# A change to a kernel

A Trainium2 kernel in raw Bass for eight cores. Each change is traced through the code before it is run; then its result is given, and at the end why.

## The inputs

The reference program's inputs, by name, type and shape, before any split over the cores:

~~~text
L0_attn_hidden_states: float32 [8, 2048, 1024]
L0_attn_Wq: float32 [256, 1024]
L0_attn_Wk: float32 [256, 1024]
L0_attn_Wv: float32 [1024, 1024]
L0_attn_Wo: float32 [1024, 1024]
L0_attn_g_weight: float32 [64]
L0_ffn_W1: float32 [4096, 1024]
L0_ffn_b1: float32 [4096]
L0_ffn_W2: float32 [1024, 4096]
L0_ffn_b2: float32 [1024]
~~~

## The kernel

This version passes the check below. Parts that the changes do not touch are left out, as marked.

~~~python
import contextlib
import math
import numpy as np
import concourse.bass as bass
import concourse.mybir as mybir
from concourse.bass_utils import run_bass_kernel_spmd
F32 = mybir.dt.float32
BF16 = mybir.dt.bfloat16
AF = mybir.ActivationFunctionType
ALU = mybir.AluOpType
AX = mybir.AxisListType.X
T = 2048
D = 1024
E = 64
FF = 4096
NT = 16
KD = 8
NI = 32
NJ = 32
SC = 1.0 / math.sqrt(32.0)
BI = 4.0 / math.sqrt(32.0)
KB = 1024
SBUF_BASE = 16512
EMPTIED_BY = {"q": "D", "k": "D", "v": "A", "kx": "A", "qfa": "A", "qfb": "A",
              "qf1": "AD", "th": "D", "wo0": "D", "wo1": "D"}
TH_SLOT = 28
N_SETUP = 29
def unit_table():
    order = [("q", 0), ("k", 0), ("v", 0), ("kx", 0), ("qfa", 0), ("qfb", 0),
             ("qf1", 0)]
    for i in range(NI):
        if i + 1 < NI:
            order += [("v", i + 1), ("kx", i + 1), ("qfa", i + 1),
                      ("qfb", i + 1), ("qf1", i + 1)]
        if i % 4 == 2 and i // 4 < 7:
            order += [("q", i // 4 + 1), ("k", i // 4 + 1)]
        if i == TH_SLOT:
            order += [("th", 0)]
        if i >= 18:
            order += [("wo0", i - 2), ("wo1", i - 2)]
    order += [("wo0", 30), ("wo1", 30), ("wo0", 31), ("wo1", 31)]
    return order
UNITS = unit_table()
UID = {u: n for n, u in enumerate(UNITS)}
A_DONE = []
D_DONE = []
# ... lines 47 to 49 left out
LOADS = [("a1", n) for n in range(16)] + [("t1", n) for n in range(3)]
# ... lines 51 to 54 left out
LOADS += [("t2", n) for n in range(3, 16)]
LID = {x: n for n, x in enumerate(LOADS)}
STG = [n % 2 for n in range(len(LOADS))]
STG[LID[("t2", 14)]] = 1
STG[LID[("t2", 15)]] = 1
ORD = [STG[:n + 1].count(STG[n]) for n in range(len(LOADS))]
A1_SLOTS = [6, 8, 10, 12, 14] + list(range(16, 27))
def updates(i):
    return i + 1 if i < 15 else i
def pair_of(g):
    if g < 4:
        return ("SS", "ST")[g % 2]
    return ("Y", "W", "SS", "ST")[g % 4]
def build_program():
    nc = bass.Bass("TRN2", target_bir_lowering=False)
    x_d = nc.dram_tensor("x", [T, D], F32, kind="ExternalInput").ap()
    wqk_d = nc.dram_tensor("wqk", [2, 128, KD, 256], F32, kind="ExternalInput").ap()
    wv_d = nc.dram_tensor("wv", [2, 128, KD, 512], F32, kind="ExternalInput").ap()
    wo_d = nc.dram_tensor("wo", [128, KD, D], F32, kind="ExternalInput").ap()
    g_d = nc.dram_tensor("g128", [128, 1], F32, kind="ExternalInput").ap()
    w1_d = nc.dram_tensor("w1r", [16, 128, 2048], F32, kind="ExternalInput").ap()
    b1_d = nc.dram_tensor("b1r", [128, 32], F32, kind="ExternalInput").ap()
    w2_d = nc.dram_tensor("w2r", [16, 128, 2048], F32, kind="ExternalInput").ap()
    b2_d = nc.dram_tensor("b2r", [1, D], F32, kind="ExternalInput").ap()
    out_d = nc.dram_tensor("out", [T, D], F32, kind="ExternalOutput").ap()
    res_scr = nc.dram_tensor("res_scr", [T, D], F32, kind="Internal").ap()
    def at(name, shape, dt, off_kb):
        return nc.alloc_sbuf_tensor_at(name, shape, dt,
                                       offset=SBUF_BASE + int(off_kb * KB))
    xnT = at("xnT", [128, NT, KD, 128], BF16, 0)
# ... lines 85 to 95 left out
    res = at("res", [128, 2, 512], F32, 32)
    osb = at("osb", [128, 2, 512], F32, 36)
    xre = at("xre", [128, 2, D], F32, 60)
    rst = at("rst", [128, 2, D], F32, 68)
    wqk = at("wqk_sb", [128, 2, KD, 256], BF16, 76)
    wv = at("wv_sb", [128, 2, KD, 512], BF16, 84)
    xr = at("xr", [128, 3, D], F32, 100)
    xn_tm = at("xn_tm", [128, 2, D], BF16, 112)
    wo = at("wo_sb", [128, KD, D], BF16, 100)
    yT = at("yT", [128, NT, KD, 128], BF16, 116)
    qblk = at("qblk", [128, 2, 8, 512], BF16, 148)
    qT = at("qT", [128, 2, 512], BF16, 164)
    kT = at("kT", [128, 2, 512], BF16, 166)
    v = at("v", [128, 2, 512], BF16, 168)
    kx = at("kx", [128, 2, 8, 64], BF16, 170)
    kf0 = at("kf0", [128, 2, 8, 8, 16], BF16, 172)
    kf1 = at("kf1", [128, 2, 2, 128], BF16, 176)
    qf0 = at("qf0", [128, 2, 8, 128], BF16, 177)
    qf1 = at("qf1", [128, 2, 2, 128], BF16, 181)
    Am = at("Am", [128, 2, 8, 128], BF16, 182)
    st0 = at("st0", [128, 2, 512], BF16, 186)
# ... lines 117 to 119 left out
    L0 = at("L0", [128, 8, 8, 16], BF16, 194)
    L1 = at("L1", [128, 2, 128], BF16, 196)
    KX = at("KX", [128, 8, 64], BF16, 196.5)
    tril = at("tril", [128, 128], BF16, 197.5)
    tril05 = at("tril05", [128, 128], BF16, 197.75)
    tio = at("tio", [128, 8, 16], F32, 198)
    Ix = at("Ix", [128, 8, 25], BF16, 198.5)
    Bh = at("Bh", [128, 8], F32, 199)
    mio = at("mio", [128, 2, 4], F32, 199.25)
    mtmp = at("mtmp", [128, 4], F32, 199.5)
    m1 = at("m1", [128, 4], F32, 199.75)
    C_G, C_EPS, C_BI, C_Z, C_O = 0, 1, 2, 3, 4
    C_S1, C_S2, C_TH, C_T1, C_T1N, C_T2, C_T2N = 5, 6, 7, 8, 9, 10, 11
    C_A1, C_A2 = 16, 32
    C_B1 = 48
    C_ST = 80
    C_MV = 104
    C_SD = 108
    C_RC = 110
    C_SS = 112
    C_SR = 128
    C_RI = 144
    C_ONES = 256
    def cc(col, n=1):
        return consts[:, col:col + n]
    nc.const_aps.register(F32, 0.0, cc(C_Z))
    nc.const_aps.register(F32, 1.0, cc(C_O))
    pSS = nc.alloc_psum_tensor("pSS", [128, 1024], F32)
    pST = nc.alloc_psum_tensor("pST", [128, 1024], F32)
    pY = nc.alloc_psum_tensor("pY", [128, 1024], F32)
    pW = nc.alloc_psum_tensor("pW", [128, 1024], F32)
    PAIR = {"SS": pSS, "ST": pST, "Y": pY, "W": pW}
    def out_bank(n):
        t = (pY, pY, pW, pW, pSS, pSS, pST, pST)[n % 8]
        return t[:, 512 * (n % 2):512 * (n % 2) + 512]
    def work_bank(u):
        return pW[:, 512 * (u % 2):512 * (u % 2) + 512]
    ctx = contextlib.ExitStack()
    def S(name):
        return ctx.enter_context(nc.semaphore(name))
    class Ring:
        def __init__(self, name, k):
            self.s = [S(f"{name}{n}") for n in range(k)]
        def inc(self, dma, i):
            dma.then_inc(self.s[i % len(self.s)], 16)
        def wait_done(self, e, i):
            e.wait_ge(self.s[i % len(self.s)], 16 * (i // len(self.s) + 1))
    dC = S("dC"); dB2 = S("dB2"); dX = Ring("dX", 3); dXT = Ring("dXT", 2)
    dQK = [S("dQK0"), S("dQK1")]; dV = [S("dV0"), S("dV1")]; dWO = S("dWO")
    dQB = S("dQB"); dYT = Ring("dYT", 2); dXR = Ring("dXR", 2)
    dRS = Ring("dRS", 2); dRL = Ring("dRL", 2); dO = Ring("dO", 2)
    dL = [S("dL0"), S("dL1")]
    sIO = S("sIO"); sSU = S("sSU")
    sLB = S("sLB"); sLA = S("sLA"); sLS = S("sLS"); sLR = S("sLR"); sXN = S("sXN")
    pS = S("pS"); pWU = S("pWU"); pYD = S("pYD"); pU = S("pU"); pH = S("pH")
    pTH = S("pTH"); pO = S("pO")
    aSQ = S("aSQ"); aW = S("aW"); aYS = S("aYS"); aRS = S("aRS"); aS0 = S("aS0")
    sA1 = S("sA1"); sA2 = S("sA2"); aG = S("aG")
    dMK = S("dMK"); dW = S("dW"); dKF = S("dKF"); dRD = S("dRD"); dRC = S("dRC")
    dNM = S("dNM"); dS1 = S("dS1"); sTR = S("sTR"); sTH = S("sTH"); sTC = S("sTC")
    sWOG = S("sWOG"); sT1 = S("sT1"); sT2 = S("sT2"); sTA = S("sTA")
    dRB = S("dRB"); dOE = S("dOE")
    def load_done(e, key):
        n = LID[key]
        e.wait_ge(dL[STG[n]], 16 * ORD[n])
    def unit_filled(e, key):
        e.wait_ge(pWU, UID[key] + 1)
    def unit_emptied(e, u):
        kind = UNITS[u][0]
        if "A" in EMPTIED_BY[kind]:
            e.wait_ge(aW, A_DONE[u])
        if "D" in EMPTIED_BY[kind]:
            e.wait_ge(dW, D_DONE[u])
    def ln_tiles(i):
        if i == 0:
            return (5, 6)
        if i <= 9:
            return (i + 6,)
        return ()
    def sync_stream(e):
        e.dma_start(out=cc(C_G), in_=g_d).then_inc(dC, 16)
        e.dma_start(out=consts[:, C_B1:C_B1 + 32], in_=b1_d).then_inc(dC, 16)
        for t in range(3):
            dX.inc(e.dma_start(out=xr[:, t, :], in_=x_d[t * 128:(t + 1) * 128, :]), t)
        def xn_out(t):
            e.wait_ge(sXN, t + 1)
            if t >= 2:
                dXT.wait_done(e, t - 2)
            dXT.inc(e.dma_start(
                out=xnT[:, t, :, :],
                in_=xn_tm[:, t % 2, :].rearrange("p (b i) -> p b i", b=KD, i=128),
                transpose=True), t)
            if t + 3 < NT:
                dX.inc(e.dma_start(out=xr[:, t % 3, :],
                                   in_=x_d[(t + 3) * 128:(t + 4) * 128, :]), t + 3)
        def q_blocks(B):
            e.wait_ge(dW, D_DONE[UID[("q", B)]])
            for h in range(8):
                e.dma_start(out=qblk[16 * h:16 * h + 16, B % 2, h, :],
                            in_=qT[16 * h:16 * h + 16, B % 2, :]).then_inc(dQB, 16)
        def y_out(i):
            e.wait_ge(dNM, i + 1)
            if i >= 2:
                dYT.wait_done(e, i - 2)
            dYT.inc(e.dma_start(
                out=yT[:, i % 16, 4 * (i // 16):4 * (i // 16) + 4, :],
                in_=ytm[:, i % 2, :].rearrange("p (b i) -> p b i", b=4, i=128),
                transpose=True), i)
        def x_again(c):
            if c >= 2:
                e.wait_ge(dW, D_DONE[UID[("wo1", 16 + c - 2)]])
            dXR.inc(e.dma_start(out=xre[:, c % 2, :],
                                in_=x_d[c * 128:(c + 1) * 128, :]), c)
        def res_out(c):
            e.wait_ge(dW, D_DONE[UID[("wo1", 16 + c)]])
            dRS.inc(e.dma_start(out=res_scr[c * 128:(c + 1) * 128, :],
                                in_=rst[:, c % 2, :]), c)
        for t in range(4):
            xn_out(t)
        q_blocks(0)
        xn_out(4)
        for i in range(NI):
            if i >= 1:
                y_out(i - 1)
            for t in ln_tiles(i):
                xn_out(t)
            if i % 4 == 2 and i // 4 < 7:
                q_blocks(i // 4 + 1)
            if i == 16:
                x_again(0)
# ... lines 250 to 256 left out
        def res_in(n):
            t, dh = (n % 16), n // 16
            if n >= 2:
                e.wait_ge(dOE, n - 1)
            dRL.inc(e.dma_start(out=res[:, n % 2, :],
                                in_=res_scr[t * 128:(t + 1) * 128,
                                            dh * 512:(dh + 1) * 512]), n)
        def final_out(n):
            t, dh = (n % 16), n // 16
            e.wait_ge(dOE, n + 1)
            dO.inc(e.dma_start(out=out_d[t * 128:(t + 1) * 128,
                                         dh * 512:(dh + 1) * 512],
                               in_=osb[:, n % 2, :]), n)
# ... lines 270 to 280 left out
    def gp_stream(e):
        e.dma_start(out=wqk[:, 0, :, :], in_=wqk_d[0]).then_inc(dQK[0], 16)
        e.iota(tio[:].rearrange("p a b -> p (a b)"), [[1, 128]], base=0,
               channel_multiplier=-1,
               allow_small_or_imprecise_dtypes=True).then_inc(sIO, 1)
        e.iota(mio[:, 0, :], [[-8, 4]], base=0, channel_multiplier=1,
               allow_small_or_imprecise_dtypes=True).then_inc(sIO, 1)
        e.iota(mio[:, 1, :], [[-16, 4]], base=-64, channel_multiplier=1,
               allow_small_or_imprecise_dtypes=True).then_inc(sIO, 1)
        e.dma_start(out=wv[:, 0, :, :], in_=wv_d[0]).then_inc(dV[0], 16)
        e.dma_start(out=wqk[:, 1, :, :], in_=wqk_d[1]).then_inc(dQK[1], 16)
        e.dma_start(out=wv[:, 1, :, :], in_=wv_d[1]).then_inc(dV[1], 16)
        e.dma_start(out=b2bc[:], in_=b2_d.broadcast_to([128, D])).then_inc(dB2, 16)
        for n, (kind, u) in enumerate(LOADS):
            if kind == "a1" and u == 6:
                e.wait_ge(sXN, NT)
                dXT.wait_done(e, NT - 2)
                dXT.wait_done(e, NT - 1)
                e.dma_start(out=wo[:], in_=wo_d).then_inc(dWO, 16)
            before = [m for m in range(n) if STG[m] == STG[n]]
            if before:
                was, wu = LOADS[before[-1]]
                done = {"a1": sA1, "a2": sA2, "t1": sT1, "t2": sT2}[was]
                e.wait_ge(done, wu + 1)
            src = w1_d[u] if kind in ("a1", "t1") else w2_d[u]
            e.dma_start(out=stg[:, STG[n], :], in_=src).then_inc(dL[STG[n]], 16)
    def vec_stream(e):
        su = [0]
        def pub(ins):
            su[0] += 1
            ins.then_inc(sSU, 1)
        def fence():
            e.wait_ge(sSU, su[0])
        pub(e.memset(cc(C_EPS), 1e-5))
        pub(e.memset(cc(C_BI), BI))
        pub(e.memset(cc(C_Z), 0.0))
        pub(e.memset(cc(C_O), 1.0))
        pub(e.memset(consts[:, C_ONES:C_ONES + 128], 1.0))
        pub(e.memset(qblk[:].rearrange("p a h t -> p (a h t)").bitcast(F32), 0.0))
        pub(e.memset(L1[:], 0.0))
        pub(e.memset(kf1[:], 0.0))
        pub(e.memset(qf1[32:64], 0.0))
        pub(e.memset(m1[:], 0.0))
        fence()
        pub(e.memset(kf1[:, :, :, 32:33], 1.0))
        pub(e.memset(qf1[32:33], 1.0))
        pub(e.memset(m1[32:33], 1.0))
        e.wait_ge(sIO, 3)
        t2 = tio[:].rearrange("p a b -> p (a b)")
        pub(e.tensor_single_scalar(tril[:], t2, 0.0, ALU.is_ge))
        pub(e.tensor_scalar(tril05[:], t2, 0.0, 0.5, ALU.is_ge, ALU.mult))
        pub(e.tensor_single_scalar(Ix[:, :, 0:16], tio[:], 0.0, ALU.is_equal))
        pub(e.tensor_single_scalar(Ix[:, :, 16:25], tio[:, :, 0:9], 0.0,
                                   ALU.is_equal))
        pub(e.tensor_scalar(mtmp[0:32], mio[0:32, 0, :], 0.0, 1.0 / 32, ALU.is_ge,
                            ALU.mult))
        pub(e.tensor_scalar(mtmp[64:128], mio[64:128, 1, :], 0.0, 0.25, ALU.is_ge,
                            ALU.mult))
        fence()
        pub(e.scalar_tensor_tensor(m1[0:32], mio[0:32, 0, :], 7.0, mtmp[0:32],
                                   ALU.is_le, ALU.mult))
        pub(e.scalar_tensor_tensor(m1[64:128], mio[64:128, 1, :], 15.0, mtmp[64:128],
                                   ALU.is_le, ALU.mult))
# ... lines 344 to 358 left out
        pub(e.tensor_copy(
            bass.AP(L1[:].tensor, L1[:].offset + 64,
                    [list(L1[:].ap[0]), [128, 2], [16, 4], [1, 16]]),
            bass.AP(Ix[:].tensor, Ix[:].offset,
                    [list(Ix[:].ap[0]), [100, 2], [25, 4], [1, 16]])))
        pub(e.tensor_copy(KX[:, :, 0:24], Ix[:, :, 0:24]))
        pub(e.tensor_copy(KX[:, :, 24:48], Ix[:, :, 1:25]))
        fence()
        pub(e.scalar_tensor_tensor(KX[:, :, 48:64], Ix[:, :, 0:16], 2.0,
                                   Bh[:].unsqueeze(2).broadcast_to([128, 8, 16]),
                                   ALU.mult, ALU.subtract))
        assert su[0] == N_SETUP
        def ln_a(t):
            dX.wait_done(e, t)
            s6 = C_ST + 12 * (t % 2)
            e.bn_stats(cc(s6, 6), xr[:, t % 3, 0:512]).then_inc(sLB, 1)
            e.bn_stats(cc(s6 + 6, 6), xr[:, t % 3, 512:1024]).then_inc(sLB, 1)
            e.wait_ge(sLB, 2 * t + 2)
            e.bn_aggr(cc(C_MV + 2 * (t % 2), 2), cc(s6, 12)).then_inc(sLA, 1)
        def ln_b(t):
            e.wait_ge(sLS, t + 1)
            e.reciprocal(cc(C_RC + t % 2), cc(C_SD + t % 2)).then_inc(sLR, 1)
            if t >= 2:
                dXT.wait_done(e, t - 2)
            e.wait_ge(sLR, t + 1)
            e.tensor_scalar(xn_tm[:, t % 2, :], xr[:, t % 3, :],
                            cc(C_MV + 2 * (t % 2)), cc(C_RC + t % 2),
                            ALU.subtract, ALU.mult).then_inc(sXN, 1)
        def empty_qk(kind, B):
            u = UID[(kind, B)]
            unit_filled(e, (kind, B))
            dst = qT if kind == "q" else kT
            e.tensor_copy(dst[:, B % 2, :], work_bank(u)).then_inc(dW, 1)
        def features_k(i):
            b = i % 2
            e.wait_ge(aW, A_DONE[UID[("kx", i)]])
            k16 = kx[:, b, :, 0:16]
            p0 = list(k16.ap[0])
            e.tensor_tensor(kf0[:, b, :, 0, :], k16, kx[:, b, :, 48:64], ALU.mult)
            e.tensor_tensor(
                kf0[:, b, :, 2:8:2, :],
# ... lines 400 to 414 left out
            e.tensor_copy(
                bass.AP(o1.tensor, o1.offset + 64, [q1, [128, 2], [16, 4], [1, 16]]),
                bass.AP(k16.tensor, k16.offset, [p0, [256, 2], [64, 4], [1, 16]])
            ).then_inc(dKF, 1)
        def raw_q(i):
            u = UID[("qf1", i)]
            unit_filled(e, ("qf1", i))
            e.tensor_copy(qf1[64:128, i % 2, :, :],
                          work_bank(u)[64:128, 0:256].rearrange(
                              "p (g f) -> p g f", g=2, f=128)).then_inc(dW, 1)
        def rms_and_scale(i):
            b = i % 2
            e.wait_ge(aRS, i + 1)
            ri = cc(C_RI + 8 * b, 8)
            e.reciprocal(ri, cc(C_SR + 8 * b, 8)).then_inc(dRC, 1)
            if i >= 2:
                dYT.wait_done(e, i - 2)
            e.wait_ge(dRC, i + 1)
            e.tensor_tensor(
                ytm[:, b, :].rearrange("p (h f) -> p h f", h=8, f=E),
                pY[:, 512 * b:512 * b + 512].rearrange("p (h f) -> p h f", h=8, f=E),
                ri.unsqueeze(2).broadcast_to([128, 8, E]), ALU.mult).then_inc(dNM, 1)
        def empty_wo(i):
            c = i - 16
            for dh in range(2):
                key = (f"wo{dh}", i)
                unit_filled(e, key)
                if dh == 0:
                    dXR.wait_done(e, c)
                    if c >= 2:
                        dRS.wait_done(e, c - 2)
                sl = slice(dh * 512, dh * 512 + 512)
                e.tensor_tensor(rst[:, c % 2, sl], work_bank(UID[key]),
                                xre[:, c % 2, sl], ALU.add).then_inc(dW, 1)
        def threshold(src, n, col):
            e.tensor_scalar(cc(C_TH), src, 1.0 / (FF * D), 1e-8, ALU.mult,
                            ALU.max).then_inc(sTH, 1)
            e.wait_ge(sTH, n + 1)
            e.tensor_scalar(cc(col), cc(C_TH), 0.5, None, ALU.mult).then_inc(sTC, 1)
            e.tensor_scalar(cc(col + 1), cc(C_TH), -0.5, None,
                            ALU.mult).then_inc(sTC, 1)
            e.wait_ge(sTC, 2 * n + 2)
        tern = [0]
        def ternary(dst, key, col, done):
            load_done(e, key)
            src = stg[:, STG[LID[key]], :]
            e.tensor_single_scalar(dst, src, cc(col + 1), ALU.is_lt).then_inc(sTA, 1)
            tern[0] += 1
            e.wait_ge(sTA, tern[0])
            e.scalar_tensor_tensor(dst, src, cc(col), dst, ALU.is_gt,
                                   ALU.subtract).then_inc(done, 1)
        def ternary1(u):
            if u >= 3:
                e.wait_ge(pH, 4 * (u - 2))
            s = (2 * u) % 6
            ternary(w1t[:, s:s + 2, :, :].rearrange("p s k f -> p (s k f)"),
                    ("t1", u), C_T1, sT1)
        def ternary2(u):
            if u == 0:
                for c in (14, 15):
                    dRS.wait_done(e, c)
            if u >= 4:
                e.wait_ge(pH, {4: 56, 5: 60}.get(u, 64))
            if u == 15:
                e.wait_ge(pO, 16)
            ternary(w2t[u][:].rearrange("p j f -> p (j f)"), ("t2", u), C_T2, sT2)
        ln_a(0)
        ln_a(1)
        ln_b(0)
        ln_b(1)
        ln_a(2)
        ln_a(3)
        ln_b(2)
        ln_b(3)
        empty_qk("q", 0)
        empty_qk("k", 0)
        ln_a(4)
        ln_b(4)
        features_k(0)
        raw_q(0)
        for i in range(NI):
            B = i // 4
            b = i % 2
            e.wait_ge(aSQ, i + 1)
            e.tensor_tensor(Am[:, b, :, :], Am[:, b, :, :],
                            tril[:].unsqueeze(1).broadcast_to([128, 8, 128]),
                            ALU.mult).then_inc(dMK, 1)
            for t in ln_tiles(i):
                ln_a(t)
# ... lines 504 to 509 left out
            if i + 1 < NI:
                raw_q(i + 1)
            e.wait_ge(aYS, i + 1)
            e.tensor_reduce(cc(C_SS + 8 * b, 8),
                            ysq[:, b, :].rearrange("p (h f) -> p h f", h=8, f=E),
                            AX, ALU.add).then_inc(dRD, 1)
            if i % 16 < 15:
                e.wait_ge(pU, updates(i))
                e.tensor_tensor(
                    st1[:, (i + 1) % 2, :, :].rearrange("p g (j f) -> p g j f",
                                                        j=4, f=E),
                    pST[:, 512:1024].rearrange("p (g j f) -> p g j f", g=2, j=4, f=E),
                    m1[:].unsqueeze(1).unsqueeze(3).broadcast_to([128, 2, 4, E]),
                    ALU.mult).then_inc(dS1, 1)
            if i % 4 == 2 and B < 7:
                empty_qk("q", B + 1)
                empty_qk("k", B + 1)
            if i == 14:
                e.wait_ge(dWO, 16)
                e.wait_ge(dC, 32)
                for k in range(KD):
                    e.tensor_scalar(wo[:, k, :], wo[:, k, :], cc(C_G), None,
                                    ALU.mult).then_inc(sWOG, 1)
            if i == TH_SLOT - 1:
                e.wait_ge(sA1, 16)
                e.tensor_reduce(cc(C_S1), cc(C_A1, 16), AX, ALU.add).then_inc(sTR, 1)
            if i == TH_SLOT:
                unit_filled(e, ("th", 0))
                th = work_bank(UID[("th", 0)])[:, 0:1]
                e.tensor_copy(cc(C_S1), th).then_inc(dW, 1)
                e.wait_ge(dW, D_DONE[UID[("th", 0)]])
                threshold(cc(C_S1), 0, C_T1)
            if i >= 18:
# ... lines 543 to 555 left out
        e.tensor_reduce(cc(C_S2), cc(C_A2, 16), AX, ALU.add).then_inc(sTR, 1)
        e.wait_ge(pTH, 1)
        threshold(pY[:, 0:1], 1, C_T2)
        ternary1(12)
# ... lines 560 to 565 left out
        for u in range(3, 15):
            ternary2(u)
        e.wait_ge(dB2, 16)
        for n in range(32):
            dh = n // 16
# ... lines 571 to 573 left out
            e.tensor_tensor(res[:, n % 2, :], res[:, n % 2, :],
                            b2bc[:, dh * 512:dh * 512 + 512], ALU.add).then_inc(dRB, 1)
            e.wait_ge(pO, n + 1)
            if n >= 2:
                dO.wait_done(e, n - 2)
            e.wait_ge(dRB, n + 1)
            e.tensor_tensor(osb[:, n % 2, :], out_bank(n), res[:, n % 2, :],
                            ALU.add).then_inc(dOE, 1)
    def sca_stream(e):
        e.wait_ge(sSU, 4)
        def ln_sqrt(t):
            e.wait_ge(sLA, t + 1)
            e.activation(cc(C_SD + t % 2), cc(C_MV + 2 * (t % 2) + 1), AF.Sqrt,
                         bias=cc(C_EPS)).then_inc(sLS, 1)
        def empty_v(i):
            unit_filled(e, ("v", i))
            e.copy(v[:, i % 2, :], work_bank(UID[("v", i)])).then_inc(aW, 1)
        def empty_kx(i):
            unit_filled(e, ("kx", i))
            e.copy(kx[:, i % 2, :, :].rearrange("p h f -> p (h f)"),
                   work_bank(UID[("kx", i)])).then_inc(aW, 1)
        def features_q(i, half):
            key = (("qfa", "qfb")[half], i)
            unit_filled(e, key)
            e.activation(
                qf0[:, i % 2, 4 * half:4 * half + 4, :].rearrange("p h f -> p (h f)"),
                work_bank(UID[key]), AF.Square).then_inc(aW, 1)
        def features_q1(i):
            unit_filled(e, ("qf1", i))
            e.activation(
                qf1[0:32, i % 2, :, :].rearrange("p g f -> p (g f)"),
                work_bank(UID[("qf1", i)])[0:32, 0:256], AF.Square).then_inc(aW, 1)
        def rms_sqrt(i):
            e.wait_ge(dRD, i + 1)
            e.activation(cc(C_SR + 8 * (i % 2), 8), cc(C_SS + 8 * (i % 2), 8), AF.Sqrt,
                         scale=1.0 / E, bias=cc(C_EPS)).then_inc(aRS, 1)
        def abs_sum(key, col, done):
            load_done(e, key)
            buf = stg[:, STG[LID[key]], :]
            e.activation(buf, buf, AF.Abs, accum_out=cc(col)).then_inc(done, 1)
        for t in range(4):
            ln_sqrt(t)
        empty_v(0)
        ln_sqrt(4)
        empty_kx(0)
        features_q(0, 0)
        features_q(0, 1)
        features_q1(0)
        for i in range(NI):
            b = i % 2
            e.wait_ge(pS, i + 1)
            e.activation(Am[:, b, :, :].rearrange("p h f -> p (h f)"), pSS[:],
                         AF.Square, bias=cc(C_BI), scale=SC).then_inc(aSQ, 1)
            if i >= 1:
                rms_sqrt(i - 1)
# ... lines 629 to 637 left out
            e.activation(ysq[:, b, :], pY[:, 512 * b:512 * b + 512],
                         AF.Square).then_inc(aYS, 1)
            if i % 16 < 15:
                e.wait_ge(pU, updates(i))
                e.mul(st0[:, (i + 1) % 2, :], pST[:, 0:512], 1.0 / 32).then_inc(aS0, 1)
            if i + 1 < NI:
                features_q1(i + 1)
# ... lines 645 to 647 left out
        rms_sqrt(31)
        e.wait_ge(dC, 32)
        for j in range(NJ):
            for p in range(2):
# ... lines 652 to 657 left out
    def ten_stream(e):
        def free_bank(u):
            if u >= 2:
                unit_emptied(e, u - 2)
        def proj_qk(kind, B):
            u = UID[(kind, B)]
            hf, b = B // 4, B % 4
            free_bank(u)
            if kind == "q":
                e.wait_ge(dQK[hf], 16)
                for t in range(4 * b, 4 * b + 4):
                    dXT.wait_done(e, t)
            o = 0 if kind == "q" else 128
            for kd in range(KD):
                mm = e.matmul(work_bank(u), wqk[:, hf, kd, o:o + 128],
                              xnT[:, 4 * b:4 * b + 4, kd, :],
                              start=(kd == 0), stop=(kd == KD - 1))
            mm.then_inc(pWU, 1)
        def proj_v(i):
            u = UID[("v", i)]
            hf, c = i // 16, i % 16
            free_bank(u)
            e.wait_ge(dV[hf], 16)
            dXT.wait_done(e, c)
            for kd in range(KD):
                mm = e.matmul(work_bank(u), xnT[:, c, kd, :], wv[:, hf, kd, :],
                              start=(kd == 0), stop=(kd == KD - 1))
            mm.then_inc(pWU, 1)
        def spread_k(i):
            u = UID[("kx", i)]
            B, c4 = i // 4, i % 4
            free_bank(u)
            e.wait_ge(dW, D_DONE[UID[("k", B)]])
            e.matmul(work_bank(u), kT[:, B % 2, 128 * c4:128 * c4 + 128],
                     KX[:].rearrange("p h f -> p (h f)"),
                     start=True, stop=True).then_inc(pWU, 1)
        def spread_q(i, half):
            key = (("qfa", "qfb")[half], i)
            u = UID[key]
            B, c4 = i // 4, i % 4
            free_bank(u)
            e.wait_ge(dW, D_DONE[UID[("q", B)]])
            for h in range(4):
                mm = e.matmul(work_bank(u)[:, 128 * h:128 * h + 128],
                              L0[:, 4 * half + h, :, :].rearrange("p o i -> p (o i)"),
                              qT[:, B % 2, 128 * c4:128 * c4 + 128],
                              start=True, stop=True)
            mm.then_inc(pWU, 1)
        def spread_q1(i):
            u = UID[("qf1", i)]
            B, c4 = i // 4, i % 4
            free_bank(u)
            for g in range(2):
                mm = e.matmul(work_bank(u)[:, 128 * g:128 * g + 128], L1[:, g, :],
                              qT[:, B % 2, 128 * c4:128 * c4 + 128],
                              start=True, stop=True)
            mm.then_inc(pWU, 1)
        def scores(i):
            B, c4 = i // 4, i % 4
            if c4 == 0:
                e.wait_ge(dQB, 128 * (B + 1))
                e.wait_ge(dW, D_DONE[UID[("k", B)]])
            if i >= 1:
                e.wait_ge(aSQ, i)
            for n in range(2):
                mm = e.matmul(pSS[:, 512 * n:512 * n + 512],
                              kT[:, B % 2, 128 * c4:128 * c4 + 128],
                              qblk[:, B % 2, 4 * n:4 * n + 4,
                                   128 * c4:128 * c4 + 128],
                              start=True, stop=True)
            mm.then_inc(pS, 1)
        def y_before(i):
            b = i % 2
# ... lines 731 to 738 left out
            unit_emptied(e, UID[("qf1", i)])
            e.wait_ge(aS0, updates(i - 1))
            e.wait_ge(dS1, updates(i - 1))
            for g in range(2):
# ... lines 743 to 749 left out
        def y_within(i):
            b = i % 2
            yb = pY[:, 512 * b:512 * b + 512]
            e.wait_ge(dMK, i + 1)
            for h in range(8):
                mm = e.matmul(yb[:, E * h:E * h + E], Am[:, b, h, :],
                              v[:, b, E * h:E * h + E], start=False, stop=True,
                              skip_group_check=True)
            mm.then_inc(pYD, 1)
        def update(i):
            b = i % 2
            first = i % 16 == 0
            e.wait_ge(dKF, i + 1)
            for h in range(8):
                e.matmul(pST[:, E * h:E * h + E],
# ... lines 765 to 767 left out
            for g in range(2):
                mm = e.matmul(pST[:, 512 + 256 * g:768 + 256 * g], kf1[:, b, g, :],
                              v[:, b, 256 * g:256 * g + 256],
                              start=(first and g == 0), stop=True,
                              skip_group_check=True)
            mm.then_inc(pU, 1)
        def proj_out(i, dh):
            u = UID[(f"wo{dh}", i)]
            c = i - 16
            free_bank(u)
            if dh == 0:
                dYT.wait_done(e, i)
                e.wait_ge(sWOG, KD)
            for k in range(KD):
                mm = e.matmul(work_bank(u), yT[:, c, k, :],
                              wo[:, k, 512 * dh:512 * dh + 512],
                              start=(k == 0), stop=(k == KD - 1))
            mm.then_inc(pWU, 1)
        proj_qk("q", 0)
        proj_qk("k", 0)
        proj_v(0)
        e.wait_ge(sSU, N_SETUP)
        spread_k(0)
        spread_q(0, 0)
        spread_q(0, 1)
        spread_q1(0)
        for i in range(NI):
# ... lines 795 to 812 left out
            if i == TH_SLOT:
# ... lines 814 to 816 left out
                e.matmul(work_bank(u)[:, 0:1], consts[:, C_ONES:C_ONES + 128],
                         cc(C_S1), start=True, stop=True).then_inc(pWU, 1)
            if i >= 18:
                proj_out(i - 2, 0)
                proj_out(i - 2, 1)
        def up(j):
            e.wait_ge(sT1, j // 2 + 1)
            for p in range(2):
# ... lines 825 to 833 left out
                if j == 20 and p == 0:
                    e.wait_ge(sTR, 2)
                    e.matmul(pY[:, 0:1], consts[:, C_ONES:C_ONES + 128], cc(C_S2),
                             start=True, stop=True).then_inc(pTH, 1)
                    e.wait_ge(sTH, 2)
                ps = PAIR[pair_of(g)]
                for half in range(2):
                    tb = 2 * p + half
                    for kd in range(KD):
                        mm = e.matmul(ps[:, 512 * half:512 * half + 512],
                                      w1t[:, j % 6, kd, :],
                                      xnT[:, 4 * tb:4 * tb + 4, kd, :],
                                      start=(kd == 0), stop=(kd == KD - 1))
                mm.then_inc(pH, 1)
        up(0)
        proj_out(30, 0)
# ... lines 850 to 855 left out
        def down_free(n):
            if n < 8:
                e.wait_ge(aG, 61 + n // 2)
            else:
                e.wait_ge(dOE, n - 7)
        def down(n, j):
            t, dh = n % 16, n // 16
            return e.matmul(out_bank(n), hT[:, j, 128 * t:128 * t + 128],
                            w2t[8 * dh + j // 4][:, j % 4, :],
                            start=(j == 0), stop=(j == NJ - 1))
        for dh in range(2):
            n0 = 16 * dh
            for j in range(NJ):
                if j % 4 == 0:
                    e.wait_ge(sT2, 8 * dh + j // 4 + 1)
                for n in range(n0, n0 + 8):
# ... lines 872 to 874 left out
                    if j == NJ - 1:
                        mm.then_inc(pO, 1)
            for n in range(n0 + 8, n0 + 16):
                down_free(n)
                for j in range(NJ):
                    mm = down(n, j)
                mm.then_inc(pO, 1)
    with ctx:
        with nc.Block() as block:
# ... lines 884 to 889 left out
def kernel(L0_attn_hidden_states, L0_attn_Wq, L0_attn_Wk, L0_attn_Wv,
           L0_attn_Wo, L0_attn_g_weight, L0_ffn_W1, L0_ffn_b1, L0_ffn_W2,
           L0_ffn_b2):
    def f32(a):
        return np.asarray(a, dtype=np.float32)
    def packed(a):
        return np.ascontiguousarray(a)
# ... lines 897 to 902 left out
    g128 = packed(np.tile(f32(L0_attn_g_weight), 2).reshape(128, 1))
# ... lines 904 to 918 left out
~~~

## The check

Each version is built for the chip and then run in the instruction-level simulator with its race detector on. The run must end, and the outputs must be finite and agree with the reference within bounds. A version can fail by a data race, a semaphore race, a deadlock, NaN or inf, wrong values, a read of memory that it has not written, or a refusal by the build. The simulator fills memory that was never written with NaN and refuses most reads of bytes that still belong to an earlier tile. The race detector takes semaphore waits and drains, with what follows from them, as order. Queue order serves between TensorE's matmuls and transposes, except in the row-tile case below; on another engine it does not order a compute instruction's write after an earlier compute instruction's read, whatever the distance. It also counts as data races, when nothing orders them, two engines on one PSUM bank and 32-partition quadrant, reads included; two matmuls from different row tiles of one tiling mode into one bank and quadrant; and two Pool instructions in which different Q7 cores both read or both write the same 16 partitions, the cores being counted from each operand's start partition. A wait on an engine's compute instruction covers its earlier compute instructions. Most reads of SBUF or PSUM bytes last written under another tensor's name are refused, padding included.

## Change 1, to the kernel above

~~~diff
--- before.py
+++ after.py
@@ -24,7 +24,8 @@
 EMPTIED_BY = {"q": "D", "k": "D", "v": "A", "kx": "A", "qfa": "A", "qfb": "A",
               "qf1": "AD", "th": "D", "wo0": "D", "wo1": "D"}
 TH_SLOT = 28
-N_SETUP = 29
+N_FIRST = 8
+N_SETUP = 27
 def unit_table():
     order = [("q", 0), ("k", 0), ("v", 0), ("kx", 0), ("qfa", 0), ("qfb", 0),
              ("qf1", 0)]
@@ -58,6 +59,7 @@
 STG[LID[("t2", 14)]] = 1
 STG[LID[("t2", 15)]] = 1
 ORD = [STG[:n + 1].count(STG[n]) for n in range(len(LOADS))]
+T_PE = 4
 A1_SLOTS = [6, 8, 10, 12, 14] + list(range(16, 27))
 def updates(i):
     return i + 1 if i < 15 else i
@@ -99,8 +101,12 @@
     rst = at("rst", [128, 2, D], F32, 68)
     wqk = at("wqk_sb", [128, 2, KD, 256], BF16, 76)
     wv = at("wv_sb", [128, 2, KD, 512], BF16, 84)
-    xr = at("xr", [128, 3, D], F32, 100)
-    xn_tm = at("xn_tm", [128, 2, D], BF16, 112)
+    xr = at("xr", [128, 4, D], F32, 60)
+    xn_tm = at("xn_tm", [128, 2, D], BF16, 200)
+    ident = at("ident", [128, 128], BF16, 48)
+    hio = at("hio", [128, 8], F32, 48.25)
+    htmp = at("htmp", [128, 8], F32, 48.5)
+    hmask = at("hmask", [128, 8], F32, 48.75)
     wo = at("wo_sb", [128, KD, D], BF16, 100)
     yT = at("yT", [128, NT, KD, 128], BF16, 116)
     qblk = at("qblk", [128, 2, 8, 512], BF16, 148)
@@ -128,7 +134,7 @@
     mio = at("mio", [128, 2, 4], F32, 199.25)
     mtmp = at("mtmp", [128, 4], F32, 199.5)
     m1 = at("m1", [128, 4], F32, 199.75)
-    C_G, C_EPS, C_BI, C_Z, C_O = 0, 1, 2, 3, 4
+    C_G, C_EPS, C_BI, C_Z, C_O, C_J = 0, 1, 2, 3, 4, 12
     C_S1, C_S2, C_TH, C_T1, C_T1N, C_T2, C_T2N = 5, 6, 7, 8, 9, 10, 11
     C_A1, C_A2 = 16, 32
     C_B1 = 48
@@ -164,18 +170,18 @@
             dma.then_inc(self.s[i % len(self.s)], 16)
         def wait_done(self, e, i):
             e.wait_ge(self.s[i % len(self.s)], 16 * (i // len(self.s) + 1))
-    dC = S("dC"); dB2 = S("dB2"); dX = Ring("dX", 3); dXT = Ring("dXT", 2)
+    dC = S("dC"); dB2 = S("dB2"); dX = Ring("dX", 4); dXT = Ring("dXT", 2)
     dQK = [S("dQK0"), S("dQK1")]; dV = [S("dV0"), S("dV1")]; dWO = S("dWO")
     dQB = S("dQB"); dYT = Ring("dYT", 2); dXR = Ring("dXR", 2)
     dRS = Ring("dRS", 2); dRL = Ring("dRL", 2); dO = Ring("dO", 2)
     dL = [S("dL0"), S("dL1")]
-    sIO = S("sIO"); sSU = S("sSU")
+    sIO = S("sIO"); sMS = S("sMS"); sSU = S("sSU")
     sLB = S("sLB"); sLA = S("sLA"); sLS = S("sLS"); sLR = S("sLR"); sXN = S("sXN")
     pS = S("pS"); pWU = S("pWU"); pYD = S("pYD"); pU = S("pU"); pH = S("pH")
-    pTH = S("pTH"); pO = S("pO")
-    aSQ = S("aSQ"); aW = S("aW"); aYS = S("aYS"); aRS = S("aRS"); aS0 = S("aS0")
+    pTH = S("pTH"); pO = S("pO"); pT = S("pT")
+    aT = S("aT"); aSQ = S("aSQ"); aW = S("aW"); aYS = S("aYS"); aRS = S("aRS"); aS0 = S("aS0")
     sA1 = S("sA1"); sA2 = S("sA2"); aG = S("aG")
-    dMK = S("dMK"); dW = S("dW"); dKF = S("dKF"); dRD = S("dRD"); dRC = S("dRC")
+    dQM = S("dQM"); dMK = S("dMK"); dW = S("dW"); dKF = S("dKF"); dRD = S("dRD"); dRC = S("dRC")
     dNM = S("dNM"); dS1 = S("dS1"); sTR = S("sTR"); sTH = S("sTH"); sTC = S("sTC")
     sWOG = S("sWOG"); sT1 = S("sT1"); sT2 = S("sT2"); sTA = S("sTA")
     dRB = S("dRB"); dOE = S("dOE")
@@ -190,6 +196,12 @@
             e.wait_ge(aW, A_DONE[u])
         if "D" in EMPTIED_BY[kind]:
             e.wait_ge(dW, D_DONE[u])
+    TURN = (pW, pSS, pST, pY)
+    def turned(e, t):
+        if t < T_PE:
+            e.wait_ge(aT, t + 1)
+        else:
+            dXT.wait_done(e, t - T_PE)
     def ln_tiles(i):
         if i == 0:
             return (5, 6)
@@ -197,21 +209,24 @@
             return (i + 6,)
         return ()
     def sync_stream(e):
+        def x_in(t):
+            dX.inc(e.dma_start(out=xr[:, t % 4, :],
+                               in_=x_d[t * 128:(t + 1) * 128, :]), t)
+        def xn_out(t):
+            e.wait_ge(sXN, t + 1)
+            if t >= T_PE:
+                if t >= T_PE + 2:
+                    dXT.wait_done(e, t - T_PE - 2)
+                dXT.inc(e.dma_start(
+                    out=xnT[:, t, :, :],
+                    in_=xn_tm[:, t % 2, :].rearrange("p (b i) -> p b i", b=KD, i=128),
+                    transpose=True), t - T_PE)
+            if t + 4 < NT:
+                x_in(t + 4)
+        for t in range(4):
+            x_in(t)
         e.dma_start(out=cc(C_G), in_=g_d).then_inc(dC, 16)
         e.dma_start(out=consts[:, C_B1:C_B1 + 32], in_=b1_d).then_inc(dC, 16)
-        for t in range(3):
-            dX.inc(e.dma_start(out=xr[:, t, :], in_=x_d[t * 128:(t + 1) * 128, :]), t)
-        def xn_out(t):
-            e.wait_ge(sXN, t + 1)
-            if t >= 2:
-                dXT.wait_done(e, t - 2)
-            dXT.inc(e.dma_start(
-                out=xnT[:, t, :, :],
-                in_=xn_tm[:, t % 2, :].rearrange("p (b i) -> p b i", b=KD, i=128),
-                transpose=True), t)
-            if t + 3 < NT:
-                dX.inc(e.dma_start(out=xr[:, t % 3, :],
-                                   in_=x_d[(t + 3) * 128:(t + 4) * 128, :]), t + 3)
         def q_blocks(B):
             e.wait_ge(dW, D_DONE[UID[("q", B)]])
             for h in range(8):
@@ -234,10 +249,8 @@
             e.wait_ge(dW, D_DONE[UID[("wo1", 16 + c)]])
             dRS.inc(e.dma_start(out=res_scr[c * 128:(c + 1) * 128, :],
                                 in_=rst[:, c % 2, :]), c)
-        for t in range(4):
+        for t in range(5):
             xn_out(t)
-        q_blocks(0)
-        xn_out(4)
         for i in range(NI):
             if i >= 1:
                 y_out(i - 1)
@@ -287,15 +300,25 @@
                allow_small_or_imprecise_dtypes=True).then_inc(sIO, 1)
         e.iota(mio[:, 1, :], [[-16, 4]], base=-64, channel_multiplier=1,
                allow_small_or_imprecise_dtypes=True).then_inc(sIO, 1)
+        e.iota(hio[:], [[-16, 8]], base=0, channel_multiplier=1,
+               allow_small_or_imprecise_dtypes=True).then_inc(sIO, 1)
+        e.memset(L1[:], 0.0).then_inc(sMS, 1)
+        e.memset(kf1[:], 0.0).then_inc(sMS, 1)
+        e.memset(qf1[32:64], 0.0).then_inc(sMS, 1)
+        e.memset(m1[:], 0.0).then_inc(sMS, 1)
+        e.memset(qblk[:, 1, :, :].rearrange("p h t -> p (h t)").bitcast(F32),
+                 0.0).then_inc(sMS, 1)
+        for t in range(4):
+            dX.wait_done(e, t)
         e.dma_start(out=wv[:, 0, :, :], in_=wv_d[0]).then_inc(dV[0], 16)
+        e.wait_ge(sXN, 8)
         e.dma_start(out=wqk[:, 1, :, :], in_=wqk_d[1]).then_inc(dQK[1], 16)
+        e.wait_ge(sXN, 10)
         e.dma_start(out=wv[:, 1, :, :], in_=wv_d[1]).then_inc(dV[1], 16)
         e.dma_start(out=b2bc[:], in_=b2_d.broadcast_to([128, D])).then_inc(dB2, 16)
         for n, (kind, u) in enumerate(LOADS):
-            if kind == "a1" and u == 6:
+            if kind == "a1" and u == 3:
                 e.wait_ge(sXN, NT)
-                dXT.wait_done(e, NT - 2)
-                dXT.wait_done(e, NT - 1)
                 e.dma_start(out=wo[:], in_=wo_d).then_inc(dWO, 16)
             before = [m for m in range(n) if STG[m] == STG[n]]
             if before:
@@ -311,22 +334,49 @@
             ins.then_inc(sSU, 1)
         def fence():
             e.wait_ge(sSU, su[0])
+        def ln_a(t):
+            dX.wait_done(e, t)
+            s6 = C_ST + 12 * (t % 2)
+            e.bn_stats(cc(s6, 6), xr[:, t % 4, 0:512]).then_inc(sLB, 1)
+            e.bn_stats(cc(s6 + 6, 6), xr[:, t % 4, 512:1024]).then_inc(sLB, 1)
+            e.wait_ge(sLB, 2 * t + 2)
+            e.bn_aggr(cc(C_MV + 2 * (t % 2), 2), cc(s6, 12)).then_inc(sLA, 1)
+        def ln_b(t):
+            e.wait_ge(sLS, t + 1)
+            e.reciprocal(cc(C_RC + t % 2), cc(C_SD + t % 2)).then_inc(sLR, 1)
+            if t >= T_PE + 2:
+                dXT.wait_done(e, t - T_PE - 2)
+            elif t >= 2:
+                e.wait_ge(pT, t - 1)
+            e.wait_ge(sLR, t + 1)
+            e.tensor_scalar(xn_tm[:, t % 2, :], xr[:, t % 4, :],
+                            cc(C_MV + 2 * (t % 2)), cc(C_RC + t % 2),
+                            ALU.subtract, ALU.mult).then_inc(sXN, 1)
         pub(e.memset(cc(C_EPS), 1e-5))
         pub(e.memset(cc(C_BI), BI))
         pub(e.memset(cc(C_Z), 0.0))
         pub(e.memset(cc(C_O), 1.0))
         pub(e.memset(consts[:, C_ONES:C_ONES + 128], 1.0))
-        pub(e.memset(qblk[:].rearrange("p a h t -> p (a h t)").bitcast(F32), 0.0))
-        pub(e.memset(L1[:], 0.0))
-        pub(e.memset(kf1[:], 0.0))
-        pub(e.memset(qf1[32:64], 0.0))
-        pub(e.memset(m1[:], 0.0))
+        e.wait_ge(sIO, 4)
+        pub(e.tensor_single_scalar(ident[:],
+                                   tio[:].rearrange("p a b -> p (a b)"), 0.0,
+                                   ALU.is_equal))
+        pub(e.tensor_single_scalar(htmp[:], hio[:], 0.0, ALU.is_ge))
         fence()
+        pub(e.scalar_tensor_tensor(hmask[:], hio[:], 15.0, htmp[:], ALU.is_le,
+                                   ALU.mult))
+        assert su[0] == N_FIRST
+        ln_a(0)
+        ln_b(0)
+        ln_a(1)
+        ln_b(1)
+        e.wait_ge(sMS, 5)
         pub(e.memset(kf1[:, :, :, 32:33], 1.0))
         pub(e.memset(qf1[32:33], 1.0))
         pub(e.memset(m1[32:33], 1.0))
-        e.wait_ge(sIO, 3)
         t2 = tio[:].rearrange("p a b -> p (a b)")
+        ln_a(2)
+        ln_b(2)
         pub(e.tensor_single_scalar(tril[:], t2, 0.0, ALU.is_ge))
         pub(e.tensor_scalar(tril05[:], t2, 0.0, 0.5, ALU.is_ge, ALU.mult))
         pub(e.tensor_single_scalar(Ix[:, :, 0:16], tio[:], 0.0, ALU.is_equal))
@@ -368,22 +418,8 @@
                                    Bh[:].unsqueeze(2).broadcast_to([128, 8, 16]),
                                    ALU.mult, ALU.subtract))
         assert su[0] == N_SETUP
-        def ln_a(t):
-            dX.wait_done(e, t)
-            s6 = C_ST + 12 * (t % 2)
-            e.bn_stats(cc(s6, 6), xr[:, t % 3, 0:512]).then_inc(sLB, 1)
-            e.bn_stats(cc(s6 + 6, 6), xr[:, t % 3, 512:1024]).then_inc(sLB, 1)
-            e.wait_ge(sLB, 2 * t + 2)
-            e.bn_aggr(cc(C_MV + 2 * (t % 2), 2), cc(s6, 12)).then_inc(sLA, 1)
-        def ln_b(t):
-            e.wait_ge(sLS, t + 1)
-            e.reciprocal(cc(C_RC + t % 2), cc(C_SD + t % 2)).then_inc(sLR, 1)
-            if t >= 2:
-                dXT.wait_done(e, t - 2)
-            e.wait_ge(sLR, t + 1)
-            e.tensor_scalar(xn_tm[:, t % 2, :], xr[:, t % 3, :],
-                            cc(C_MV + 2 * (t % 2)), cc(C_RC + t % 2),
-                            ALU.subtract, ALU.mult).then_inc(sXN, 1)
+        ln_a(3)
+        ln_b(3)
         def empty_qk(kind, B):
             u = UID[(kind, B)]
             unit_filled(e, (kind, B))
@@ -478,15 +514,11 @@
             if u == 15:
                 e.wait_ge(pO, 16)
             ternary(w2t[u][:].rearrange("p j f -> p (j f)"), ("t2", u), C_T2, sT2)
-        ln_a(0)
-        ln_a(1)
-        ln_b(0)
-        ln_b(1)
-        ln_a(2)
-        ln_a(3)
-        ln_b(2)
-        ln_b(3)
         empty_qk("q", 0)
+        e.wait_ge(dW, D_DONE[UID[("q", 0)]])
+        for h in range(8):
+            e.tensor_scalar(qblk[:, 0, h, :], qT[:, 0, :], hmask[:, h:h + 1], None,
+                            ALU.mult).then_inc(dQM, 1)
         empty_qk("k", 0)
         ln_a(4)
         ln_b(4)
@@ -524,10 +556,10 @@
             if i % 4 == 2 and B < 7:
                 empty_qk("q", B + 1)
                 empty_qk("k", B + 1)
-            if i == 14:
+            if i in (16, 17):
                 e.wait_ge(dWO, 16)
                 e.wait_ge(dC, 32)
-                for k in range(KD):
+                for k in range(4 * (i - 16), 4 * (i - 16) + 4):
                     e.tensor_scalar(wo[:, k, :], wo[:, k, :], cc(C_G), None,
                                     ALU.mult).then_inc(sWOG, 1)
             if i == TH_SLOT - 1:
@@ -581,6 +613,7 @@
                             ALU.add).then_inc(dOE, 1)
     def sca_stream(e):
         e.wait_ge(sSU, 4)
+        e.activation(cc(C_J), cc(C_Z), AF.Sqrt)
         def ln_sqrt(t):
             e.wait_ge(sLA, t + 1)
             e.activation(cc(C_SD + t % 2), cc(C_MV + 2 * (t % 2) + 1), AF.Sqrt,
@@ -611,8 +644,15 @@
             load_done(e, key)
             buf = stg[:, STG[LID[key]], :]
             e.activation(buf, buf, AF.Abs, accum_out=cc(col)).then_inc(done, 1)
-        for t in range(4):
+        def turn_out(t):
+            e.wait_ge(pT, t + 1)
+            e.copy(xnT[:, t, :, :].rearrange("p k f -> p (k f)"),
+                   TURN[t][:]).then_inc(aT, 1)
+        ln_sqrt(0)
+        for t in range(1, 4):
             ln_sqrt(t)
+            turn_out(t - 1)
+        turn_out(3)
         empty_v(0)
         ln_sqrt(4)
         empty_kx(0)
@@ -666,7 +706,7 @@
             if kind == "q":
                 e.wait_ge(dQK[hf], 16)
                 for t in range(4 * b, 4 * b + 4):
-                    dXT.wait_done(e, t)
+                    turned(e, t)
             o = 0 if kind == "q" else 128
             for kd in range(KD):
                 mm = e.matmul(work_bank(u), wqk[:, hf, kd, o:o + 128],
@@ -678,7 +718,7 @@
             hf, c = i // 16, i % 16
             free_bank(u)
             e.wait_ge(dV[hf], 16)
-            dXT.wait_done(e, c)
+            turned(e, c)
             for kd in range(KD):
                 mm = e.matmul(work_bank(u), xnT[:, c, kd, :], wv[:, hf, kd, :],
                               start=(kd == 0), stop=(kd == KD - 1))
@@ -715,7 +755,10 @@
         def scores(i):
             B, c4 = i // 4, i % 4
             if c4 == 0:
-                e.wait_ge(dQB, 128 * (B + 1))
+                if B == 0:
+                    e.wait_ge(dQM, 8)
+                else:
+                    e.wait_ge(dQB, 128 * B)
                 e.wait_ge(dW, D_DONE[UID[("k", B)]])
             if i >= 1:
                 e.wait_ge(aSQ, i)
@@ -783,6 +826,15 @@
                               wo[:, k, 512 * dh:512 * dh + 512],
                               start=(k == 0), stop=(k == KD - 1))
             mm.then_inc(pWU, 1)
+        e.wait_ge(sSU, N_FIRST)
+        for t in range(T_PE):
+            e.wait_ge(sXN, t + 1)
+            for kd in range(KD):
+                mm = e.matmul(TURN[t][:, 128 * kd:128 * kd + 128],
+                              xn_tm[:, t % 2, 128 * kd:128 * kd + 128], ident[:],
+                              start=True, stop=True)
+            mm.then_inc(pT, 1)
+        e.wait_ge(aT, 1)
         proj_qk("q", 0)
         proj_qk("k", 0)
         proj_v(0)
~~~

### Trace

1. Hunks in order.
- N_FIRST = 8; N_SETUP 29 → 27; T_PE = 4.
- xr becomes 4 slots at 60–76 KiB, the bytes of xre (60–68) and rst (68–76). xn_tm moves to 200–204 KiB. New ident (48), hio (48.25), htmp (48.5), hmask (48.75).
- C_J = 12. Ring dX has 4 semaphores. New sMS, pT, aT, dQM.
- TURN = (pW, pSS, pST, pY); turned(t) waits aT or dXT index t − 4.
- sync: x_in on slot t % 4; DMA transposes only for t ≥ 4; q_blocks(0) removed.
- gp: iota hio, five memsets on sMS, new waits on dX and sXN; the wo load moves to ("a1", 3) and loses two dXT waits.
- vec: ident, htmp, hmask built; ln_a/ln_b(0..3) interleaved with setup; qblk slot 0 built with hmask; wo scaling moved to i = 16, 17.
- sca: a dummy Sqrt into C_J; turn_out copies TURN[t] to xnT.
- ten: turned() waits; scores waits dQM or dQB 128·B; 32 matmuls against ident into TURN[t].

2. Setup counts. Five memsets plus ident, htmp, hmask give 8 = N_FIRST. Five pubs went to gp and three were added: 29 − 5 + 3 = 27. Both asserts hold.

3. Space. xn_tm ends at 16512 + 204·1024 = 225408 bytes, below 224 KiB = 229376. Lines 85–95 and 117–119 hold the other allocations and are left out, so overlap at 48–49 and 200–204 KiB is not decided here.

4. Operands. The new matmuls take bf16 xn_tm [128,128] and bf16 ident and write 128 fp32 columns inside one bank. `start=True` on each clears bits only and nothing accumulates; the Trainium skill, page "PSUM — Partial Sum Buffer", allows such packing. turn_out reads 1024 fp32 columns of PSUM on ScalarE, under its 4K limit. tio holds j − p, so is_equal 0 yields the identity, and xn.T @ I is the transpose.

5. hmask. hio = p − 16h; is_ge 0 times is_le 15 is 1 for p in 16h..16h+15. Is it ordered? `e.wait_ge(sIO, 4)` precedes the hio reads, fence() orders htmp, and a later fence at a count above 8 orders hmask before the qblk writes. qT slot 0 is covered by `e.wait_ge(dW, D_DONE[UID[("q", 0)]])`. The eight writes fill qblk[:, 0] whole, and scores(0) waits dQM ≥ 8.

6. dQB. q_blocks(1..7) add 128 each, so block B needs 128·B: B = 1 gives 128, B = 7 gives 896, which matches. q_blocks(1) writes slot 1 after gp's memset: its dW wait is on a vector instruction that follows `e.wait_ge(sMS, 5)`. q_blocks(2) overwrites the diagonal blocks of slot 0, and the off-diagonal zeros remain.

7. xn_tm ring. ln_b(2) waits pT ≥ 1, ln_b(3) pT ≥ 2, ln_b(4) pT ≥ 3 (tile 2, slot 0), ln_b(5) pT ≥ 4 (tile 3, slot 1). ln_b(6) waits dXT index 0, tile 4's transpose; ln_b(15) waits index 9, tile 13. Each wait names the last reader of the slot. turned(4) is dXT index 0, value 16; turned(15) is index 11, value 96 on dXT1, reached after six transposes.

8. xr ring. x_in(t+4) follows `e.wait_ge(sXN, t + 1)`, which covers ln_b(t) and the earlier bn_stats. x_again(0) at i = 16 writes xre over xr after xn_out(15) waited sXN ≥ 16. rst is written by vector at i ≥ 18 over slots read at i ≤ 9; between them vector waits on its own later instructions (dRC, sLR), which orders the reads.

9. Deadlock at the start? Vector: ln_a(0) needs dX; ln_b(0) needs sLS 1. Scalar: ln_sqrt(0), ln_sqrt(1), turn_out(0) on pT 1, ln_sqrt(2), turn_out(1), ln_sqrt(3), turn_out(2), turn_out(3). ln_sqrt(3) needs ln_a(3), after ln_b(2), which needs pT 1 only. PE needs sSU 8 and sXN t+1. No cycle forms. gp's sXN ≥ 8 and ≥ 10 are met at i = 1 and i = 3; wqk[1] is first used for B = 4 at i = 14. The wait sXN ≥ 16 now precedes load a1 3; it is met at i = 9, and A1_SLOTS puts that load's use at slot 12, so nothing earlier needs it.

10. PSUM reuse. proj_qk("q",0) writes pW after aT ≥ 1 and turned(0..3), so aT ≥ 4 precedes every later PE write to pW, pSS, pST, pY. Scalar reads TURN[t] while PE writes TURN[t+1], a different tensor. Vector's first PSUM read, empty_qk, follows pWU and hence aT ≥ 4.

11. wo. It sits at 100–116 KiB, now shared with no printed buffer, so the dropped dXT waits protect nothing. Scaling reaches sWOG 8 at vector i = 17; proj_out(16, 0) at PE i = 18 waits for it. Vector i = 17 needs only PE work up to i = 17.

12. Dummy Sqrt. It reads C_Z after sSU ≥ 4 and writes column 12, which no printed line reads.

13. Stats columns, vector write after vector read. bn_stats(2) rewrites s6 read by bn_aggr(0): ln_b(0) waited sLS 1, which follows sLA 1. bn_aggr(2) rewrites C_MV slot 0, read by ln_b(0)'s tensor_scalar: ln_b(2) comes later, and no fence lies between, because the first fence after ln_b(0) follows ln_b(2). Waits in between: ln_a(1) waits `sLB ≥ 4`, on bn_stats(1), issued after that tensor_scalar, so it is covered. bn_aggr(3) against ln_b(1): its own `sLB ≥ 8` wait covers all earlier vector work. Scalar's read of C_MV in ln_sqrt(0) is covered by sLS. C_SD: ln_sqrt(2) rewrites slot 0 after sLA 3, which follows reciprocal(0). C_RC: reciprocal(2) follows the sLB wait likewise.

14. New Pool neighbours. iota hio, memset L1 and memset kf1 all start at partition 0 over 128 partitions, so core k writes partitions 16k..16k+15 in each. Then `e.memset(qf1[32:64], 0.0)` starts at partition 32. The check counts cores from each operand's start partition, so cores 0 and 1 write partitions 32–47 and 48–63. In `e.memset(kf1[:], 0.0)` just before and `e.memset(m1[:], 0.0)` just after, cores 2 and 3 write those partitions. Is there a wait between them? Each only does `.then_inc(sMS, 1)`; gp never waits on sMS or sIO, and the dX waits after them concern DMAs. The Trainium skill, page "GPSIMD Engine Reference", warns that consecutive Pool instructions are no barrier between Q7 cores. The check's rule speaks of the same 16 partitions, not the same bytes, so different tensors do not close it. This is a data race.

15. Weighing. Steps 2–13 close on printed lines, apart from the overlaps left out in step 3. Step 14 is present on every schedule and arises in gp's first instructions, before any data reaches the main loop. The forecast is a data race between the qf1[32:64] memset and its neighbouring full-width Pool writes.

Verdict before the run: it fails with a data race (chance of passing: 14 in 100).

### Result

The version failed with a data race.

~~~text
RaceCondition: Serialization hazard (Pool instruction with Q7 core 2 writing SBUF partitions 32-47 then Pool instruction with Q7 core 0 writing SBUF partitions 32-47): the earlier instruction is Pool instruction #11 and engine Pool is only synchronized with Pool instructions through #4 when the current instruction issues; two Q7 cores both reading, or both writing, the same 16 SBUF partitions at the same time can corrupt data and hang the Pool engine (seen on trn2 hardware). Make the Pool engine wait for the earlier instruction's completion before it issues the current one.
Earlier instruction:
I-7578 :  PL Memset out=[dt.bfloat16@kf1_85_set:[[512, 128], [1, 512]]] mode=Const constant=0  update:S[sMS]++1
Current instruction:
I-7579 :  PL Memset out=[dt.bfloat16@qf1_87_set+16384:[[512, 32], [1, 512]]] mode=Const constant=0  update:S[sMS]++1
~~~

## Trying a fix

Step 14 found this: instruction #11 is `e.memset(kf1[:], 0.0)`, core 2 on partitions 32-47, and the next is the `qf1[32:64]` memset, core 0 there. Pool is synchronized only through #4. It must wait on `sMS` before that memset and again before the `m1` memset.

~~~diff
--- before.py
+++ after.py
@@ -305,5 +305,7 @@
         e.memset(L1[:], 0.0).then_inc(sMS, 1)
         e.memset(kf1[:], 0.0).then_inc(sMS, 1)
+        e.wait_ge(sMS, 2)
         e.memset(qf1[32:64], 0.0).then_inc(sMS, 1)
+        e.wait_ge(sMS, 3)
         e.memset(m1[:], 0.0).then_inc(sMS, 1)
         e.memset(qblk[:, 1, :, :].rearrange("p h t -> p (h t)").bitcast(F32),
~~~

Count 2 covers the `L1` and `kf1` memsets and the earlier iotas; count 3 covers `qf1[32:64]` before `m1`. Both counts come from instructions already issued, so Pool cannot deadlock, and the total of 5 stays. The remaining full-width writes map cores alike. The remaining risk is a hidden fault, above all an overlap at 48 or 200 KiB with left-out allocations; the printed orders closed in the trace, so passing is likelier. Chance of passing: 81 in 100.

The patched version passed the check.

The run confirms that the two waits close the fault and that no second one showed in the simulator; the patched version was not run on a chip. The patch cures the race and gives up the overlap of the `qf1` memset with its neighbours. "It must wait ... and again" is too strong: issued after the `qblk` memset, the slice would need one wait. The forecast's overlap risk rested on left-out lines.

## Why change 1 failed

The deciding rule comes from the check: Q7 cores are counted from each operand's start partition, and two different cores may not both write the same 16 partitions unordered, whatever the tensor. Before the change this memset ran on VectorE, where the rule does not apply.

The message reports corruption and hangs seen on trn2; this kernel was not run on a chip.

The trace in hindsight. Step 14 decided it, by the real cause. The result settles which neighbour is reported: `kf1`, on partitions 32-47.

Step 14 cited the skill's warning; the check's rule carried the finding. Steps 8, 9 and 11 rested partly on left-out lines: the calls of `empty_wo` and of `ln_b` in the loop, the use of `A1_SLOTS`, the TensorE loop. So step 15 said too much in writing that steps 2 to 13 close on printed lines apart from the overlaps of step 3. Step 3 left overlaps open; the patched version passed, so they raised no failure in the simulator.

To carry over. When an instruction on a partition slice moves from VectorE to GpSimd, compare the start partition of its output with those of the Pool writes that no wait separates from it, and the start partitions of its inputs with those of such Pool reads. If different cores then both write, or both read, the same 16 partitions, even in different tensors, the check needs a semaphore wait or an explicit drain between them, or a start partition that gives both the same cores.
